# A change to a kernel

A Trainium2 kernel in raw Bass. Each change is traced through the code before it is run; then its result is given, and at the end why.

## The inputs

From the reference program:

~~~python
kernel_name = 'mk_gnn_resnorm_d2_gnn_r8_0d7f06'
~~~

The reference program's inputs, by name, type and shape:

~~~text
x: float32 [12500, 128]
src: int32 [212500]
dst: int32 [212500]
edge_attr_128: float32 [212500, 128]
L0_gnn_WQ: float32 [128, 128]
L0_gnn_WK: float32 [128, 128]
L0_gnn_WV: float32 [128, 128]
L0_gnn_WE: float32 [128, 128]
L0_gnn_bn_gamma: float32 [128]
L0_gnn_bn_beta: float32 [128]
L1_gnn_W: float32 [128, 128]
L1_gnn_att_src: float32 [128]
L1_gnn_att_dst: float32 [128]
L1_gnn_bias_gat: float32 [128]
L1_gnn_W1: float32 [128, 128]
L1_gnn_b1: float32 [128]
L1_gnn_g1: float32 [128]
L1_gnn_be1: float32 [128]
L1_gnn_W2: float32 [128, 128]
L1_gnn_b2: float32 [128]
L1_gnn_g2: float32 [128]
L1_gnn_be2: float32 [128]
~~~

## The kernel

This version passes the check below. Parts that the changes do not touch are left out, as marked.

~~~python
from contextlib import ExitStack
import concourse.bass as bass
from concourse import mybir
F32 = mybir.dt.float32
I32 = mybir.dt.int32
ALU = mybir.AluOpType
ACT = mybir.ActivationFunctionType
AX = mybir.AxisListType.X
P = 128
D = 128
H = 8
DH = D // H
N = 12500
E = 212500
G = 512
NG = -(-N // G)
NP = NG * G
T = G // P
NB = NP // P
CE = 512
# ... lines 21 to 27 stand in the diff
W = 64
SG = N // NG
ROW1 = 132
LAST = E - (NC - 1) * CE
FAR_ROW = 32
SHIFTS = N // W + 1
FAR = 1.0e6
MASKED = -1.0e30
NORM_EPS = 1e-5
# ... lines 37 to 42 stand in the diff
SM_EPS = 1e-16
ROW0 = 2 * D + H
SLOPE = 0.2
CLIP = 5.0
assert V % U == 0 and U == B and NG * SG == N and (NG - 5) % 4 == 0 and CR * CJ == NC and LAST <= P and NG % 2 == 1
WQ, WK, WV, WE, W1G, WM1, WM2 = range(7)
(GAMMA0, BETA0, ASRC, ADST, BGAT, B1, G1, BE1, B2, G2, BE2) = range(11)
class Steps:
    def __init__(self, eng, sem, start=0):
        self.eng, self.sem, self.start, self.n = eng, sem, start, 0
# ... lines 53 to 59 left out
    for sem in sems:
# ... lines 61 to 98 left out
def window_base(nc, eng, m, c, j):
    base = eng.value_load(m["base_row"][0:1, bass.ds(c, 1)], min_val=0, max_val=N - 1)
    return nc.s_assert_within(base + j * W, 0, N - 1, skip_runtime_bounds_check_because="j*64 is at most the chunk's "
                              "largest destination less base[c]")
def base_registers(eng, ctx, n, name):
    return [ctx.enter_context(eng.register(name=f"{name}{i}")) for i in range(n)]
def load_bases(eng, m, regs, c):
    eng.load(regs, m["base_row"][0:1, bass.ds(c, len(regs))])
def known_base(nc, eng, reg):
    return nc.s_assert_within(eng.snap(reg), 0, N - 1, skip_runtime_bounds_check_because="a chunk's base is one of its destinations")
def at(i, n):
    return bass.ds(i * n, n)
def row(ap, i):
    entry = ap[bass.ds(i, 1)]
# ... lines 113 to 115 left out
def landed(i, slot, each, slots):
    return before(i, slot, each, slots) + each
def build(nc, xt, xk, src_cols, dst_rows, dst_cols, edges, weights, vectors, out):
    with ExitStack() as ctx:
        def sb(name, shape, dt=F32):
            return ctx.enter_context(nc.sbuf_tensor(name, shape, dt))
# ... lines 122 to 128 stand in the diff
        m["x1t_table"] = dram("x1t_table", [P, NP])
        m["den_rows"] = dram("den_rows", [H, NP])
        m["inv_rows"] = dram("inv_rows", [H, NP])
        m["den_row1"] = dram("den_row1", [NP])
        m["inv_row1"] = dram("inv_row1", [NP])
        m["local_table"] = dram("local_table", [NC, CE])
        m["base_table"] = dram("base_table", [NC], I32)
        m["far_table"] = dram("far_table", [NC], I32)
        m["acc"] = sb("acc", [P, 2, NP])
# ... lines 138 to 141 left out
        m["ident"] = sb("ident", [P, P])
        m["iota"] = sb("iota", [P, W])
        m["shifts"] = sb("shifts", [P, SHIFTS])
        m["used"] = []
# ... lines 146 to 153 stand in the diff
        m["off"] = sb("off", [P, K, W])
        spare = m["pw"].rearrange("p b k w -> p (b k w)")
        m["rate"] = spare[:, 0:NB]
        m["both"] = spare[:, NB:3 * NB].rearrange("p (n a) -> p n a", a=2)
        m["self_logit"] = spare[:, 3 * NB:4 * NB]
        nodes0(nc, m, xt)
# ... lines 160 to 178 stand in the diff
        cols_i = acc[:, 0, 3 * CJ * CE:3 * CJ * CE + NC * K].bitcast(I32).rearrange("p (c k) -> p c k", k=K)
        nodes_x = acc[:, 1, :].rearrange("p (g k q) -> p g k q", k=T, q=P)
        base_f = sb("base_f", [P, CJ])
        base_i = sb("base_i", [P, CJ], I32)
        far_f = sb("far_f", [P, CJ])
        far_i = sb("far_i", [P, CJ], I32)
        base_all_i = sb("base_all_i", [P, NC], I32)
# ... lines 186 to 194 stand in the diff
        kv_in = m["rows_in"][0:U]
        local_in = [sem(f"local_in{u}") for u in range(4)]
        local_ready, local_stored, line_made = sem("local_ready"), sem("local_stored"), sem("line_made")
        hot_ready, hott_ready = sem("hot_ready"), sem("hott_ready")
        sums_out, turned = sem("sums_out"), sem("spread_and_turned")
        gated, scored = sem("gated"), sem("scored")
        line_split = sem("line_split")
        halves_made = sem("halves_made")
        weighed, valued, summed, added = sem("weighed"), sem("valued"), sem("summed"), sem("added")
# ... lines 204 to 209 stand in the diff
        halves = sb("halves", [P, W])
        kv = sb("kv_g", [P, U, K, ROW0])
        hot = sb("hot", [P, 4, K, W])
        hott = sb("hott", [P, 2, CE // 2])
        prod = sb("prod", [P, CE])
        score = sb("score", [P, 2, K * H])
# ... lines 216 to 222 stand in the diff
        block = ctx.enter_context(nc.Block())
        @block.sync
        def _(sp):
            sp.dma_start(rows_i, dst_rows.rearrange("(p j) e -> p j e", j=CJ)).then_inc(rows_in, 16)
            sp.dma_start(cols_i, dst_cols).then_inc(cols_in, 16)
            def load_src(first, i):
                sp.dma_start(idx[:, i], src_cols[:, bass.ds(first, B * K)]).then_inc(src_in[i], 16)
            def load_edges(c, u):
                sp.dma_start(eat[:, u % 4], edges[bass.ds(c, 1)].rearrange("a d e -> d (a e)")).then_inc(edge_in[u % 4], 16)
# ... lines 232 to 274 stand in the diff
                sp.wait_ge(turned, c + 1)
                if not (peeled and c + 4 >= NC):
                    load_local(c + 4, v)
                    load_edges(c + 4, v)
                    load_window(v, v)
                if v % B == 5 and not (peeled and c + 11 >= NC):
                    sp.wait_ge(kv_in[7], landed(c, v % U, 16 * K, U))
# ... lines 282 to 284 left out
        def _(pool):
            nc.gpsimd.memset(m["ident"][:], 0.0).then_inc(ident_zero, 1)
            pool.wait_ge(ident_zero, 1)
            nc.gpsimd.affine_select(out=m["ident"][:], in_=m["ident"][:], compare_op=ALU.not_equal, fill=1.0,
                                    base=0, pattern=[[-1, P]], channel_multiplier=1).then_inc(made, 1)
            nc.gpsimd.iota(m["iota"][:], pattern=[[1, W]], base=0, channel_multiplier=0,
                           allow_small_or_imprecise_dtypes=True).then_inc(made, 1)
            nc.gpsimd.iota(m["shifts"][:], pattern=[[W, SHIFTS]], base=0, channel_multiplier=0,
# ... lines 293 to 298 left out
            nc.gpsimd.memset(acc[:, 0], 0.0).then_inc(clear, 1)
            def gather(c, v, last=False):
                u, i = v % U, v // B
                if u == 0:
                    pool.wait_ge(src_in[i], landed(c, v, 16, V))
                alone(pool, m["passed"])
                for k in range(-(-LAST // P) if last else K):
                    nc.gpsimd.indirect_dma_start(
                        out=kv[:, u, k, 0:2 * D], out_offset=None, in_=m["kv_table"],
                        in_offset=bass.IndirectOffsetOnAxis(ap=idx[:, i, u * K + k:u * K + k + 1],
                                                            axis=0)).then_inc(kv_in[u], 16)
            for s in range(STAGES):
                pool.wait_ge(kv_stored[s], 16 * (-(-(NG - s) // STAGES)))
            for u in range(U):
                gather(u, u)
            def body(c, v, peeled):
                pool.wait_ge(summed, c + 1 + LEAD)
                gather(c + U, (v + U) % V, peeled and c + U == NC - 1)
            over_chunks(pool, body, NC - U, V)
            pool.wait_ge(made, 5)
            pool.wait_ge(clear, 1)
        @block.tensor
# ... lines 321 to 327 stand in the diff
                        pe.wait_ge(xk_in[piece], 16)
                if g >= 2:
                    pe.wait_ge(taken, 2 * g - 2)
                for k in range(T):
# ... lines 332 to 344 stand in the diff
                if not first:
# ... lines 346 to 352 stand in the diff
                        mm = nc.tensor.matmul(ps_q[:, b, half, at(j, D)], hott[at(half, W), b, at(j, P)], qw[at(half, W), u % 4],
                                              start=True, stop=True)
                if first:
                    mm.then_inc(turned, 1)
            def sum_up(c, u):
                b = u % 2
                pe.wait_ge(hot_ready, c + 1)
                pe.wait_ge(valued, c + 1)
                pe.wait_ge(sums_out, c - 1 + LEAD)
                for j in range(K // 2):
                    for half in range(2):
                        mm = nc.tensor.matmul(ps_sum[at(half, W), b, 0:D + H], hot[:, u % 4, half * 2 + j], kv[:, u, half * 2 + j, D:ROW0],
                                              start=(j == 0), stop=(j == K // 2 - 1))
                mm.then_inc(summed, 1)
            def turn_sums(c, u):
                b = u % 2
                pe.wait_ge(sums_out, c + 1 + LEAD)
                pe.wait_ge(added, c - 1 + LEAD)
# ... lines 371 to 390 stand in the diff
                if g >= STAGES:
                    act.wait_ge(kv_stored[g % STAGES], 16 * (g // STAGES))
                for half in range(2):
# ... lines 394 to 405 stand in the diff
                act.wait_ge(turned, c - 1 + LEAD)
                nc.scalar.copy(sums[:, b], ps_sum[:, b, 0:D + H]).then_inc(sums_out, 1)
            def weigh(c, u):
                act.wait_ge(scored, c + 1)
# ... lines 410 to 420 stand in the diff
            do = Steps(dve, step).ordered
            dve.wait_ge(rows_in, 16)
            do(nc.vector.tensor_copy(rows, rows_i))
            do(nc.vector.tensor_scalar(low, rows, 0.0, FAR, ALU.is_lt, ALU.mult))
# ... lines 425 to 428 left out
            do(nc.vector.tensor_tensor(far_f[0:CR, :], far_f[0:CR, :], base_f[0:CR, :], ALU.subtract))
            nc.vector.tensor_copy(far_i[0:CR, :], far_f[0:CR, :]).then_inc(base_ready, 1)
# ... lines 431 to 436 stand in the diff
            dve.wait_ge(base_back, 48)
            do(nc.vector.tensor_copy(base_all[:], base_all_i[:]))
# ... lines 439 to 446 left out
            do(nc.vector.tensor_scalar(fold[:], line[:], W - 0.5, float(W), ALU.is_gt, ALU.mult))
            nc.vector.tensor_tensor(line[:], line[:], fold[:], ALU.subtract).then_inc(line_split, 1)
            nc.vector.tensor_tensor(halves[:], m["ident"][:, 0:W], m["ident"][:, W:P], ALU.add).then_inc(halves_made, 1)
            lead(dve, [gated, added], LEAD)
            def one_hot(c, u):
                slots = m["dst_local"][:, bass.ds(c, 1), :].rearrange("p a k -> p (a k)")
                for k in range(K):
                    last = nc.vector.tensor_scalar(hot[:, u % 4, k], m["iota"][:], slots[:, k:k + 1], None, ALU.is_equal)
                last.then_inc(hot_ready, 1)
            def one_hot_turned(c, u):
                dve.wait_ge(local_in[u % 4], landed(c, u % 4, 32, 4))
                nc.vector.tensor_scalar(hott[:, u % 2], local[:, u % 4], line[:], None, ALU.is_equal).then_inc(hott_ready, 1)
            def attend(c, u):
                b = u % 2
                short = 16 * (K - -(-LAST // P)) if isinstance(c, int) and c == NC - 1 else 0
                dve.wait_ge(turned, c + 1)
                dve.wait_ge(kv_in[u], landed(c, u, 16 * K, U) - short)
                nc.vector.tensor_tensor(prod[:].rearrange("p (h k d) -> p h k d", h=2, d=D),
                                        ps_q[:, b].rearrange("p h (k d) -> p h k d", d=D),
                                        kv[:, u, :, 0:D].rearrange("p (h k) d -> p h k d", h=2), ALU.mult).then_inc(mult, 1)
                dve.wait_ge(mult, c * 2 + 1)
                halved = prod[:].rearrange("p (h e) -> p h e", h=2)
                nc.vector.tensor_tensor(halved, halved, ps_eh[:, b], ALU.mult).then_inc(gated, 1)
                dve.wait_ge(gated, c + 1 + LEAD)
                nc.vector.tensor_reduce(score[:, b], prod[:].rearrange("p (h d) -> p h d", d=DH), AX,
                                        ALU.add).then_inc(mult, 1)
                dve.wait_ge(mult, c * 2 + 2)
                nc.vector.tensor_scalar(score[:, b], score[:, b], CLIP, -CLIP, ALU.min, ALU.max).then_inc(scored, 1)
            def value(c, u):
                dve.wait_ge(weighed, c + 1)
                values = kv[:, u, :, D:2 * D].rearrange("p k (h d) -> p k h d", d=DH)
                nc.vector.tensor_tensor(values, values, ps_weights.unsqueeze(3).to_broadcast([P, K, H, DH]),
                                        ALU.mult).then_inc(valued, 1)
            bases = base_registers(dve, regs, U, "dve0_base")
            def add_up(c, u):
                b = u % 2
                window = acc[:, 0:2, bass.ds(known_base(nc, dve, bases[u]), W)]
                dve.wait_ge(turned, c + 1 + LEAD)
# ... lines 485 to 487 left out
            for c in range(3):
                one_hot(c, c)
# ... lines 490 to 501 stand in the diff
                if not (peeled and c + 1 >= NC):
                    attend(c + 1, (u + 1) % U)
                if not (peeled and c + 3 >= NC):
                    one_hot(c + 3, (u + 3) % U)
                    one_hot_turned(c + 3, (u + 3) % U)
                if not (peeled and c + 1 >= NC):
# ... lines 508 to 514 stand in the diff
        ps = lambda name, shape: ctx.enter_context(nc.psum_tensor(name, shape, F32))
        src_in, edge_in, kv_in = sem("far0_src_in"), sem("far0_edge_in"), sem("far0_kv_in")
        hot_ready, turned, copied = sem("far0_hot_ready"), sem("far0_turned"), sem("far0_copied")
        spread, scored, weighed = sem("far0_spread"), sem("far0_scored"), sem("far0_weighed")
# ... lines 519 to 524 stand in the diff
        hot = sb("far0_hot", [P, K, W])
# ... lines 526 to 531 stand in the diff
        def _(sp):
# ... lines 533 to 539 stand in the diff
        @block.gpsimd
        def _(pool):
            def body(c, j, visit):
                pool.wait_ge(src_in, visit * 16)
                alone(pool, m["passed"])
                for k in range(K):
                    nc.gpsimd.indirect_dma_start(
                        out=kv[:, k], out_offset=None, in_=m["kv_table"],
                        in_offset=bass.IndirectOffsetOnAxis(ap=idx[:, k:k + 1], axis=0)).then_inc(kv_in, 16)
            over_far_windows(pool, m, body)
        @block.tensor
        def _(pe):
            def body(c, j, visit):
                pe.wait_ge(edge_in, visit * 32)
# ... lines 554 to 561 stand in the diff
                    nc.tensor.matmul(ps_q[:, k], hott[:, at(k, P)], qw[:], start=True, stop=True)
                for k in range(K):
                    mm = nc.tensor.matmul(ps_eh[:, k], eat[:, at(k, P)], m["w"][:, WE], start=True, stop=True)
                mm.then_inc(spread, 1)
                pe.wait_ge(valued, visit)
                alone(pe, m["passed"])
                for k in range(K):
                    nc.tensor.matmul(ps_sum[:, 0:W], kv[:, k, D:2 * D], hot[:, k], start=(k == 0), stop=(k == K - 1))
                for k in range(K):
                    mm = nc.tensor.matmul(ps_sum[0:H, W:2 * W], pex[:, k], hot[:, k], start=(k == 0), stop=(k == K - 1))
                mm.then_inc(summed, 1)
            over_far_windows(pe, m, body)
        @block.scalar
# ... lines 575 to 581 stand in the diff
        @block.vector
        def _(dve):
            dve.sem_inc(step, 4)
            def body(c, j, visit):
                do = Steps(dve, step, visit * 4).ordered
                do(nc.vector.tensor_tensor(nodes[:], m["iota"][:], m["shifts"][:, bass.ds(j, 1)].to_broadcast([P, W]),
                                           ALU.add))
                nc.vector.tensor_tensor(hot[:], m["dst_local"][:, bass.ds(c, 1), :].rearrange("p a k -> p (a k)")
# ... lines 590 to 594 left out
                do(nc.vector.tensor_tensor(prod[:], ps_q[:], kv[:, :, 0:D], ALU.mult))
                do(nc.vector.tensor_tensor(prod[:], prod[:], ps_eh[:], ALU.mult))
                do(nc.vector.tensor_reduce(score[:], prod[:].rearrange("p k (h d) -> p (k h) d", d=DH), AX, ALU.add))
                nc.vector.tensor_scalar(score[:], score[:], CLIP, -CLIP, ALU.min, ALU.max).then_inc(scored, 1)
                dve.wait_ge(weighed, visit)
                values = kv[:, :, D:2 * D].rearrange("p k (h d) -> p k h d", d=DH)
                nc.vector.tensor_tensor(values, values, pex[:].unsqueeze(3).to_broadcast([P, K, H, DH]),
                                        ALU.mult).then_inc(valued, 1)
                base = window_base(nc, dve, m, c, j)
                window, weights = m["acc"][:, 0, bass.ds(base, W)], m["acc"][0:H, 1, bass.ds(base, W)]
                dve.wait_ge(summed, visit)
                nc.vector.tensor_tensor(weights, weights, ps_sum[0:H, W:2 * W], ALU.add).then_inc(added, 1)
                nc.vector.tensor_tensor(window, window, ps_sum[:, 0:W], ALU.add).then_inc(added, 1)
# ... lines 608 to 624 left out
def nodes0(nc, m, xt):
    with ExitStack() as ctx:
        done_with, m["used"] = m["used"], []
        sem = lambda name: counted(nc, ctx, m, name)
        sb = lambda name, shape, dt=F32: ctx.enter_context(nc.sbuf_tensor(name, shape, dt))
        ps = lambda name, shape: ctx.enter_context(nc.psum_tensor(name, shape, F32))
        xt_in = [sem(f"xt_in{piece}") for piece in range(len(PIECES))]
        prepared, wt_turned, wt_copied, wa_made, wa_ready = (sem("prepared"), sem("wt_turned"), sem("wt_copied"),
                                                             sem("wa_made"), sem("wa_ready"))
        den_out = [sem(f"den_out{piece}") for piece in range(len(DEN_PIECES))]
        inv_back = [sem(f"inv_back{piece}") for piece in range(len(DEN_PIECES))]
# ... lines 636 to 643 left out
        acc, third, vec, w = m["acc"], m["third"], m["vec"], m["w"]
        rate, both = m["rate"], m["both"]
# ... lines 646 to 648 left out
        mv, scale, shift = sb("bn_mv", [P, 2]), sb("bn_scale", [P, 1]), sb("bn_shift", [P, 1])
# ... lines 650 to 667 left out
        def _(sp):
            for piece in range(len(DEN_PIECES)):
                sp.dma_start(inv_part[piece], den_part[piece]).then_inc(den_out[piece], 16)
            for piece, (first, end) in enumerate(PIECES):
                sp.wait_ge(inv_back[piece], 16)
                sp.dma_start(third[:, first * G:end * G], xt[:, first * G:end * G]).then_inc(xt_in[piece], 16)
# ... lines 674 to 681 left out
        def _(pool):
            for piece, (first, end) in enumerate(PIECES):
                pool.wait_ge(xt_in[piece], 16)
# ... lines 685 to 690 left out
            def put_aside(g):
                pool.wait_ge(scaled, g + 1)
                nc.gpsimd.tensor_copy(both[:, at(g, T)], xl[:, g % 4, :, D:D + 2]).then_inc(aside, 1)
            for g in range(NG):
                pool.wait_ge(ln_var, g + 1)
                one_over_deviation(nc, rate[:, at(g, T)], lvar[:, g % 2], m["power"][:]).then_inc(ln_dev, 1)
# ... lines 697 to 702 left out
        def _(pe):
            nc.tensor.matmul(ps_wide[:, 0, 0:D], w[:, W1G], m["ident"][:], start=True, stop=True).then_inc(wt_turned, 1)
            def spread_inv(g):
                if g >= 2:
                    pe.wait_ge(divided, g - 1)
                nc.tensor.matmul(ps_wide[:, g % 2], heads[:], acc[0:H, 1, at(g, G)], start=True, stop=True).then_inc(inv_spread, 1)
# ... lines 709 to 711 left out
            for piece, (first, end) in enumerate(DEN_PIECES):
                pe.wait_ge(inv_back[piece], 16)
# ... lines 714 to 722 left out
            def variance(g):
# ... lines 724 to 726 left out
                for k in range(T):
                    mm = nc.tensor.matmul(ps_small[:, g % 2, k:k + 1], sq[:, g % 2, at(k, P)], over_d[:], start=True, stop=True)
                mm.then_inc(var_made, 1)
            def multiply(g):
# ... lines 731 to 733 left out
                for k in range(T):
                    mm = nc.tensor.matmul(ps_xl[:, g % 2 * T + k, 0:ROW1], third[:, at(g * T + k, P)], waug[:],
                                          start=True, stop=True)
                mm.then_inc(rows_made, 1)
# ... lines 738 to 749 left out
        def _(act):
            act.wait_ge(wt_turned, 1)
            nc.scalar.copy(w1gt[:], ps_wide[:, 0, 0:D]).then_inc(wt_copied, 1)
            for piece in range(len(DEN_PIECES)):
                act.wait_ge(inverted, piece + 1)
                act.dma_start(den_part[piece], inv_part[piece]).then_inc(inv_back[piece], 16)
            act.wait_ge(ct_ready, 1)
            for g in range(NG):
# ... lines 758 to 761 left out
                nc.scalar.activation(third[:, at(g, G)], ps_wide[:, g % 2], ACT.Identity, bias=ct[:]).then_inc(yc_ready, 1)
        @block.vector
        def _(dve):
            do = Steps(dve, h_step).ordered
            nc.vector.tensor_copy(heads[:].rearrange("p (b d) -> p b d", d=DH),
                                  m["ident"][0:H, 0:H].unsqueeze(2).to_broadcast([H, H, DH])).then_inc(heads_made, 1)
            nc.vector.memset(over_d[:], 1.0 / D).then_inc(prepared, 1)
            nc.vector.tensor_scalar(centre_w[:], m["ident"][:], 1.0 / D, None, ALU.subtract).then_inc(prepared, 1)
            do(nc.vector.memset(waug[:], 0.0))
            do(nc.vector.tensor_copy(waug[:, 0:D], w[:, W1G]))
            def invert(piece):
                dve.wait_ge(den_out[piece], 16)
                nc.vector.reciprocal(inv_part[piece], inv_part[piece]).then_inc(inverted, 1)
            def divide(g):
                part = acc[:, 0, at(g, G)]
                dve.wait_ge(inv_spread, g + 1)
                nc.vector.tensor_tensor(part, part, ps_wide[:, g % 2], ALU.mult).then_inc(divided, 1)
            def slice_stats(g):
                dve.wait_ge(h_ready, g + 1)
                nc.vector.bn_stats(stats[:, g], acc[:, 0, at(g, SG)]).then_inc(counted_slices, 1)
# ... lines 782 to 797 left out
            nc.vector.tensor_tensor(scale[:], dev[:], vec[:, GAMMA0:GAMMA0 + 1], ALU.mult).then_inc(scale_ready, 1)
# ... lines 799 to 804 left out
            def add_eps(g):
# ... lines 806 to 808 left out
                nc.vector.tensor_scalar(lvar[:, g % 2], ps_small[:, g % 2, 0:T], NORM_EPS, None, ALU.add).then_inc(ln_var, 1)
            def scale_rows(g):
# ... lines 811 to 815 left out
                nc.vector.tensor_tensor(xl[:, g % 4], ps_xl[:, at(g % 2, T), 0:ROW1],
                                        rate[:, at(g, T)].unsqueeze(2).to_broadcast([P, T, ROW1]), ALU.mult).then_inc(scaled, 1)
# ... lines 818 to 831 left out
def edges1(nc, m, src_cols):
    with ExitStack() as ctx:
        sem = lambda name: ctx.enter_context(nc.semaphore(name))
        sb = lambda name, shape, dt=F32: ctx.enter_context(nc.sbuf_tensor(name, shape, dt))
        ps = lambda name, shape: ctx.enter_context(nc.psum_tensor(name, shape, F32))
# ... lines 837 to 841 left out
        largest, turned, column = sem("largest"), sem("max_turned_and_spread"), sem("max_column")
# ... lines 843 to 864 left out
        ps_sum = ps("ps_sum1", [P, 2, CE // 2])
# ... lines 866 to 868 left out
        acc, third = m["acc"], m["third"]
        rate, both, self_logit = m["rate"], m["both"], m["self_logit"]
# ... lines 871 to 873 left out
        def _(sp):
            def load_src(first, i):
                sp.dma_start(idx[:, i], src_cols[:, bass.ds(first, B * K)]).then_inc(src_in[i], 16)
            bases = base_registers(sp, regs, U, "sp1_base")
            def load_window(u):
                base = known_base(nc, sp, bases[u])
                sp.dma_start(adw[:, u], m["ad_row"][bass.ds(base, W)].partition_broadcast(P)).then_inc(ad_in[u], 16)
# ... lines 881 to 886 left out
            sp.dma_start(m["x1t_table"][:, at(0, G)], x1t[:, 0]).then_inc(x1_stored[0], 16)
# ... lines 888 to 890 left out
            for g in range(1, NG):
                sp.wait_ge(x1_ready, g + 1)
                sp.dma_start(m["x1t_table"][:, at(g, G)], x1t[:, g]).then_inc(x1_stored[g // 5], 16)
            def body(c, u, peeled):
# ... lines 895 to 899 left out
                if u % B == 0 and not (peeled and c + 2 * B >= NC):
                    sp.wait_ge(xl_in[u + B - 1], landed(c, u, 16 * K, V) + past[u + B - 1])
# ... lines 902 to 923 left out
        def _(pe):
            lead(pe, [summed], LEAD)
            nc.tensor.matmul(ps_tops[0:NB, 0, 0:P], both[:, :, 1], m["ident"][:], start=True, stop=True).then_inc(ad_turned, 1)
            def spread_rate(g):
                if g >= 2:
                    pe.wait_ge(x1_ready, g - 1)
                for k in range(T):
                    mm = nc.tensor.matmul(ps_lg[:, g % 2, at(k, P)], rate[:, g * T + k:g * T + k + 1].to_broadcast([P, P]),
                                          m["ident"][:], start=True, stop=True)
                mm.then_inc(rate_spread, 1)
            def spread_self(g):
# ... lines 935 to 937 left out
                for k in range(T):
                    mm = nc.tensor.matmul(ps_lg[:, 2 + g % 2, at(k, P)],
# ... lines 940 to 958 left out
                nc.tensor.matmul(ps_top[0:W, u % 2, 0:P], top[:, u % 2], m["ident"][:], start=True, stop=True).then_inc(turned, 1)
            def spread_max(c, u):
                pe.wait_ge(column, c + 1)
                mm = nc.tensor.matmul(ps_max[:, u % 2, 0:W], col[:, u % 2:u % 2 + 1].to_broadcast([W, P]),
# ... lines 963 to 985 left out
        def _(act):
# ... lines 987 to 995 left out
            bases = base_registers(act, regs, V + 2, "act1_base")
            def weigh(c, u, j, first=False):
                b = u % 2
                base = known_base(nc, act, bases[j])
# ... lines 1000 to 1029 left out
        def _(dve):
# ... lines 1031 to 1074 left out
            bases = base_registers(dve, regs, U + 2, "dve1_base")
# ... lines 1076 to 1138 left out
def far_windows1(nc, m, src_cols):
    with ExitStack() as ctx:
        sem = lambda name: ctx.enter_context(nc.semaphore(name))
        sb = lambda name, shape, dt=F32: ctx.enter_context(nc.sbuf_tensor(name, shape, dt))
        ps = lambda name, shape: ctx.enter_context(nc.psum_tensor(name, shape, F32))
        ones_set = sem("far1_ones_set")
        src_in, ad_in, xl_in = sem("far1_src_in"), sem("far1_ad_in"), sem("far1_xl_in")
        summed_logit, largest, turned = sem("far1_summed_logit"), sem("far1_largest"), sem("far1_turned")
# ... lines 1147 to 1156 left out
        ps_top, ps_max, ps_sum = ps("far1_ps_top", [P, G]), ps("far1_ps_max", [P, G]), ps("far1_ps_sum", [P, CE])
        acc, third = m["acc"], m["third"]
        block = ctx.enter_context(nc.Block())
        @block.sync
        def _(sp):
            def body(c, j, visit):
                sp.dma_start(idx[:], src_cols[:, at(c, K)]).then_inc(src_in, 16)
                base = window_base(nc, sp, m, c, j)
# ... lines 1165 to 1178 left out
        def _(pe):
            pe.wait_ge(ones_set, 1)
            def body(c, j, visit):
                pe.wait_ge(largest, visit)
                alone(pe, m["passed"])
                nc.tensor.transpose(ps_top[0:W, 0:P], top[:], m["ident"][:]).then_inc(turned, 1)
                pe.wait_ge(column, visit)
                nc.tensor.matmul(ps_max[:, 0:W], col[:].to_broadcast([W, P]), m["ident"][0:W, 0:W],
                                 start=True, stop=True).then_inc(spread, 1)
# ... lines 1188 to 1190 left out
                for k in range(K):
                    mm = nc.tensor.matmul(ps_sum[:, W:2 * W], ones[:], pw[:, k], start=(k == 0), stop=(k == K - 1))
# ... lines 1193 to 1195 left out
        def _(act):
            def body(c, j, visit):
# ... lines 1198 to 1202 left out
                base = window_base(nc, act, m, c, j)
# ... lines 1204 to 1209 left out
        def _(dve):
            nc.vector.memset(ones[:], 1.0).then_inc(ones_set, 1)
            dve.sem_inc(step, 6)
            def body(c, j, visit):
# ... lines 1214 to 1225 left out
                base = window_base(nc, dve, m, c, j)
# ... lines 1227 to 1240 left out
def nodes1(nc, m, out):
    with ExitStack() as ctx:
        sem = lambda name: ctx.enter_context(nc.semaphore(name))
        sb = lambda name, shape, dt=F32: ctx.enter_context(nc.sbuf_tensor(name, shape, dt))
        ps = lambda name, shape: ctx.enter_context(nc.psum_tensor(name, shape, F32))
        acc, vec, w, third = m["acc"], m["vec"], m["w"], m["third"]
# ... lines 1247 to 1267 left out
        scale, shift, dev = sb("scale1", [P, 2]), sb("shift1", [P, 2]), sb("dev1", [P, 2])
# ... lines 1269 to 1304 left out
        def _(pe):
# ... lines 1306 to 1320 left out
            for g in range(NG):
# ... lines 1322 to 1327 left out
                for k in range(T):
                    nc.tensor.matmul(ps_y[:, g % 4, k], third[:, at(g * T + k, P)], centre2[:], start=True, stop=False)
                    mm = nc.tensor.matmul(ps_y[:, g % 4, k], r[:, g % 4, at(k, P)], centre1[:], start=False, stop=True)
                mm.then_inc(y_turned, 1)
        @block.scalar
        def _(act):
            def hidden(g):
                if g >= 4:
                    act.wait_ge(lin2, g - 3)
                nc.scalar.activation(r[:, g % 4, 0:SG], acc[:, 0, at(g, SG)], ACT.Relu, bias=shift[:, 0:1],
                                     scale=scale[:, 0:1]).then_inc(relu_ready, 1)
# ... lines 1339 to 1350 left out
            def last_relu(g):
                if g >= 4:
                    act.wait_ge(y_turned, g - 3)
                nc.scalar.activation(r[:, g % 4], acc[:, 1, at(g, G)], ACT.Relu, bias=shift[:, 1:2],
                                     scale=scale[:, 1:2]).then_inc(h_ready, 1)
# ... lines 1356 to 1371 left out
            nc.vector.tensor_scalar(centre1[:], m["ident"][:], 1.0 / D, None, ALU.subtract).then_inc(centres_made, 1)
            nc.vector.tensor_scalar(centre2[:], m["ident"][:], 1.0 / D, 2.0, ALU.subtract, ALU.mult).then_inc(centres_made, 1)
# ... lines 1374 to 1473 left out
~~~

## The check

Each version is built for the chip and then run in the instruction-level simulator with its race detector on. The run must end, and the outputs must be finite and agree with the reference within bounds. A version can fail by a data race, a semaphore race, a deadlock, NaN or inf, wrong values, a read of memory that it has not written, or a refusal by the build. The simulator fills memory that was never written with NaN and refuses most reads of bytes that still belong to an earlier tile.

## Change 1, to the kernel above

~~~diff
--- before.py
+++ after.py
@@ -21,7 +21,7 @@
 K = CE // P
 U, V = 8, 16
 B = 8
-STAGES = 3
+STAGES = 4
 NC = -(-(-(-E // CE)) // V) * V
 CR = 104
 CJ = NC // CR
@@ -37,6 +37,7 @@
 PIECES = ((0, 3), (3, 12), (12, NG))
 DEN_PIECES = ((0, 2), (2, 9), (9, 17), (17, NG))
 XK_PIECES = ((0, 2), (2, 6), (6, 11), (11, 18), (18, NG))
+CLEAR_PIECES = ((0, 8), (8, 15), (15, 20), (20, NG))
 LEAD = 2
 DMA_LEAD = 16
 ATTN_EPS = 1e-6
@@ -122,7 +123,6 @@
         def dram(name, shape, dt=F32):
             return nc.dram_tensor(name, shape, dt, kind="Internal").ap()
         m = {}
-        m["q_table"] = dram("q_table", [NP, D])
         m["kv_table"] = dram("kv_table", [NP, 2 * D])
         m["xl_table"] = dram("xl_table", [NP, ROW1])
         m["ad_row"] = dram("ad_row", [NP])
@@ -146,8 +146,8 @@
         m["passed"] = ctx.enter_context(nc.semaphore("passed"))
         m["rows_in"] = [ctx.enter_context(nc.semaphore(f"rows_in{i}")) for i in range(V)]
         m["power"] = sb("power", [P, T])
-        edges0(nc, m, xk, src_cols, dst_rows, dst_cols, edges, weights, vectors)
-        far_windows0(nc, m, src_cols, edges)
+        edges0(nc, m, xt, xk, src_cols, dst_rows, dst_cols, edges, weights, vectors)
+        far_windows0(nc, m, xt, src_cols, edges)
         m["third"] = sb("third", [P, NP])
         m["raw"] = sb("raw", [P, 4, K, W])
         m["pw"] = sb("pw", [P, 2, K, W])
@@ -160,19 +160,19 @@
         edges1(nc, m, src_cols)
         far_windows1(nc, m, src_cols)
         nodes1(nc, m, out)
-def edges0(nc, m, xk, src_cols, dst_rows, dst_cols, edges, weights, vectors):
+def edges0(nc, m, xt, xk, src_cols, dst_rows, dst_cols, edges, weights, vectors):
     with ExitStack() as ctx:
         sem = lambda name: counted(nc, ctx, m, name)
         sb = lambda name, shape, dt=F32: ctx.enter_context(nc.sbuf_tensor(name, shape, dt))
         ps = lambda name, shape: ctx.enter_context(nc.psum_tensor(name, shape, F32))
         acc = m["acc"]
-        weights_in, rows_in, cols_in = sem("weights_in"), sem("rows_in"), sem("cols_in")
+        kv_weights_in, weights_in, rows_in, cols_in = sem("kv_weights_in"), sem("weights_in"), sem("rows_in"), sem("cols_in")
         xk_in = [sem(f"xk_in{piece}") for piece in range(len(XK_PIECES))]
         base_ready, base_stored, base_back = sem("base_ready"), sem("base_stored"), sem("base_back")
         ident_zero, made, step, scratch_free = sem("ident_zero"), sem("made"), sem("pro_step"), sem("scratch_free")
         projected, taken = sem("projected"), sem("taken")
         kv_stored = [sem(f"kv_stored{s}") for s in range(STAGES)]
-        q_stored = [sem(f"q_stored{s}") for s in range(2)]
+        q_scaled, q_made, q_kept = sem("q_scaled"), sem("q_made"), sem("q_kept")
         rows = acc[0:CR, 0, 0:CJ * CE].rearrange("p (j e) -> p j e", e=CE)
         low = acc[0:CR, 0, CJ * CE:2 * CJ * CE].rearrange("p (j e) -> p j e", e=CE)
         rows_i = acc[0:CR, 0, 2 * CJ * CE:3 * CJ * CE].bitcast(I32).rearrange("p (j e) -> p j e", e=CE)
@@ -186,9 +186,7 @@
         base_all = sb("base_all", [P, NC])
         far_row = sb("far_row", [P, NC + 1])
         kv_out = sb("kv_out", [P, STAGES, T, 2 * D])
-        q_out = sb("q_out", [P, 2, T, D])
         kv_rows = m["kv_table"].rearrange("(g p k) d -> g p (k d)", k=T, p=P)
-        q_rows = m["q_table"].rearrange("(g p k) d -> g p (k d)", k=T, p=P)
         src_in = [sem(f"src_in{i}") for i in range(2)]
         edge_in = [sem(f"edge_in{u}") for u in range(4)]
         window_in = [sem(f"window_in{u}") for u in range(4)]
@@ -204,6 +202,7 @@
         mult, clear = sem("mult"), sem("cleared")
         idx = sb("idx", [P, 2, B * K], I32)
         eat = sb("eat", [P, 4, CE])
+        xw = sb("xw", [P, 4, W])
         qw = sb("qw", [P, 4, D])
         local = sb("local", [P, 4, CE // 2])
         line, fold = sb("line", [P, 1]), sb("fold", [P, 1])
@@ -216,7 +215,9 @@
         sums = sb("sums", [P, 2, D + H])
         ps_pair = ps("ps_pair", [P, 2, 2, CE])
         ps_eh, ps_q = ps_pair[:, :, :, 0:CE // 2], ps_pair[:, :, :, CE // 2:CE]
-        ps_sum = ps("ps_sum", [P, 2, CE // 2])
+        ps_sums = ps("ps_sum", [P, CE])
+        ps_sum = ps_sums[:, 0:2 * (D + H)].rearrange("p (b d) -> p b d", d=D + H)
+        ps_own = ps_sums[:, 2 * (D + H):2 * (D + H) + D]
         ps_turn = ps("ps_turn", [P, 2, CE])
         ps_weights = ps("ps_weights", [P, CE])[:, 0:K * H].rearrange("p (k h) -> p k h", h=H)
         regs = ctx.enter_context(ExitStack())
@@ -232,43 +233,43 @@
             bases = base_registers(sp, regs, V, "sp0_base")
             def load_window(u, j):
                 base = known_base(nc, sp, bases[j])
-                for half in range(2):
-                    sp.dma_start(qw[at(half, W), u % 4], m["q_table"][bass.ds(base, W), :]).then_inc(window_in[u % 4], 16)
+                sp.dma_start(xw[:, u % 4], xt[:, bass.ds(base, W)]).then_inc(window_in[u % 4], 16)
             def load_local(c, u):
                 for half in range(2):
                     sp.dma_start(local[at(half, W), u % 4], m["local_table"][bass.ds(c, 1), at(half, CE // 2)]
                                  .partition_broadcast(W)).then_inc(local_in[u % 4], 16)
             load_src(0, 0)
             load_src(B * K, 1)
+            def store_kv(g):
+                sp.wait_ge(taken, 2 * g + 2)
+                sp.dma_start(kv_rows[g], kv_out[:, g % STAGES].rearrange("p k d -> p (k d)")).then_inc(kv_stored[g % STAGES], 16)
+            for g in range(3):
+                store_kv(g)
             sp.wait_ge(base_ready, 1)
             sp.dma_start(m["base_table"].rearrange("(p j) -> p j", j=CJ), base_i[0:CR, :]).then_inc(base_stored, 16)
             sp.dma_start(m["far_table"].rearrange("(p j) -> p j", j=CJ), far_i[0:CR, :]).then_inc(base_stored, 16)
-            def store_kv(g):
-                sp.wait_ge(taken, 2 * g + 2)
-                sp.dma_start(kv_rows[g], kv_out[:, g % STAGES].rearrange("p k d -> p (k d)")).then_inc(kv_stored[g % STAGES], 16)
+            for g in range(3, 6):
+                store_kv(g)
             sp.wait_ge(local_ready, 1)
             sp.dma_start(m["local_table"].rearrange("(p j) e -> p j e", j=CJ), low).then_inc(local_stored, 16)
-            for g in range(6):
+            for g in range(6, 9):
                 store_kv(g)
             sp.wait_ge(base_stored, 32)
             sp.dma_start(m["base_row"][0:1, 0:NC], m["base_table"].unsqueeze(0)).then_inc(base_back, 16)
             sp.dma_start(m["base_row"][FAR_ROW:FAR_ROW + 1, 0:NC], m["far_table"].unsqueeze(0)).then_inc(base_back, 16)
             sp.dma_start(base_all_i[:], m["base_table"].partition_broadcast(P)).then_inc(base_back, 16)
-            for g in range(6, NG):
+            for g in range(9, NG - 4):
+                store_kv(g)
+            sp.wait_ge(base_back, 48)
+            load_bases(sp, m, bases[0:4], 0)
+            for u in range(4):
+                load_window(u, u)
+            for g in range(NG - 4, NG):
                 store_kv(g)
             sp.wait_ge(local_stored, 16)
             for u in range(4):
                 load_local(u, u)
                 load_edges(u, u)
-            for g in range(NG):
-                sp.wait_ge(taken, 2 * NG + g + 1)
-                sp.dma_start(q_rows[g], q_out[:, g % 2].rearrange("p k d -> p (k d)")).then_inc(q_stored[g % 2], 16)
-            sp.wait_ge(base_back, 48)
-            for s in range(2):
-                sp.wait_ge(q_stored[s], 16 * ((NG + 1 - s) // 2))
-            load_bases(sp, m, bases[0:4], 0)
-            for u in range(4):
-                load_window(u, u)
             def body(c, v, peeled):
                 if v == 0:
                     load_bases(sp, m, bases[0:V - 4] if peeled else bases, c + 4)
@@ -321,7 +322,7 @@
         def _(pe):
             lead(pe, [summed], LEAD)
             wkv = m["w"][:, WK:WV + 1, :].rearrange("p a d -> p (a d)")
-            pe.wait_ge(weights_in, 32)
+            pe.wait_ge(kv_weights_in, 16)
             for g in range(NG):
                 for piece, (first, end) in enumerate(XK_PIECES):
                     if g == first:
@@ -332,13 +333,17 @@
                     mm = nc.tensor.matmul(ps_pair[:, g % 2, k // 2, at(k % 2, 2 * D)], nodes_x[:, g, k], wkv, start=True, stop=True)
                     if k % 2 == 1:
                         mm.then_inc(projected, 1)
-            for g in range(NG):
-                pe.wait_ge(taken, 2 * NG - 2 + g // 2 * 2 if g < 4 else 2 * NG + g - 3)
-                for k in range(T):
-                    mm = nc.tensor.matmul(ps_pair[:, 1 - g % 4 // 2, g % 2, at(k, D)], nodes_x[:, g, k], m["w"][:, WQ], start=True, stop=True)
-                mm.then_inc(projected, 1)
             pe.wait_ge(made, 5)
-            pe.wait_ge(taken, 3 * NG)
+            pe.wait_ge(weights_in, 48)
+            pe.wait_ge(q_scaled, 1)
+            pe.wait_ge(taken, 2 * NG)
+            def make_q(c, u):
+                pe.wait_ge(window_in[u % 4], landed(c, u % 4, 16, 4))
+                if not (isinstance(c, int) and c == 0):
+                    pe.wait_ge(q_kept, c)
+                for half in range(2):
+                    mm = nc.tensor.matmul(ps_own[at(half, W)], xw[:, u % 4], m["w"][:, WQ], start=True, stop=True)
+                mm.then_inc(q_made, 1)
             def spread_out(c, u, first=False):
                 b = u % 2
                 pe.wait_ge(edge_in[u % 4], landed(c, u % 4, 16, 4))
@@ -346,7 +351,7 @@
                     pe.wait_ge(gated, c - 1 + LEAD)
                 for k in range(K):
                     nc.tensor.matmul(ps_eh[:, b, k // 2, at(k % 2, D)], eat[:, u % 4, at(k, P)], m["w"][:, WE], start=True, stop=True)
-                pe.wait_ge(window_in[u % 4], landed(c, u % 4, 32, 4))
+                pe.wait_ge(q_kept, c + 1)
                 pe.wait_ge(hott_ready, c + 1)
                 for j in range(K // 2):
                     for half in range(2):
@@ -371,20 +376,27 @@
                 nc.tensor.matmul(ps_turn[:, b, 0:W], sums[:, b, 0:D], halves[:], start=True, stop=True)
                 nc.tensor.matmul(ps_turn[0:H, b, W:2 * W], sums[:, b, D:D + H], halves[:],
                                  start=True, stop=True).then_inc(turned, 1)
+            for c in range(3):
+                make_q(c, c)
             pe.wait_ge(halves_made, 1)
             spread_out(0, 0, True)
             spread_out(1, 1, True)
             def body(c, u, peeled):
                 sum_up(c, u)
+                if not (peeled and c + 3 >= NC):
+                    make_q(c + 3, (u + 3) % U)
                 if not (peeled and c + 2 >= NC):
                     spread_out(c + 2, (u + 2) % U)
                 turn_sums(c, u)
             over_chunks(pe, body, NC, U)
         @block.scalar
         def _(act):
-            act.dma_start(m["w"][:], weights).then_inc(weights_in, 16)
+            act.dma_start(m["w"][:, WK:WV + 1], weights[:, WK:WV + 1]).then_inc(kv_weights_in, 16)
             for piece, (first, end) in enumerate(XK_PIECES):
                 act.dma_start(acc[:, 1, first * G:end * G], xk[:, first * G:end * G]).then_inc(xk_in[piece], 16)
+                if piece == 1:
+                    act.dma_start(m["w"][:, WQ], weights[:, WQ]).then_inc(weights_in, 16)
+                    act.dma_start(m["w"][:, WE:], weights[:, WE:]).then_inc(weights_in, 16)
             act.dma_start(m["vec"][:], vectors).then_inc(weights_in, 16)
             lead(act, [sums_out], LEAD)
             for g in range(NG):
@@ -394,12 +406,6 @@
                     act.wait_ge(projected, 2 * g + half + 1)
                     nc.scalar.activation(kv_out[:, g % STAGES, 2 * half:2 * half + 2].rearrange("p k d -> p (k d)"),
                                          ps_pair[:, g % 2, half], ACT.Identity).then_inc(taken, 1)
-            for g in range(NG):
-                if g >= 2:
-                    act.wait_ge(q_stored[g % 2], 16 * (g // 2))
-                act.wait_ge(projected, 2 * NG + g + 1)
-                nc.scalar.activation(q_out[:, g % 2].rearrange("p k d -> p (k d)"), ps_pair[:, 1 - g % 4 // 2, g % 2],
-                                     ACT.Identity, scale=DH ** -0.5).then_inc(taken, 1)
             def keep_sums(c, u):
                 b = u % 2
                 act.wait_ge(summed, c + 1 + LEAD)
@@ -410,11 +416,18 @@
                 scores = score[:, u % 2].rearrange("p (k h) -> p k h", h=H)
                 nc.scalar.activation(kv[:, u, :, 2 * D:ROW0], scores, ACT.Exp)
                 nc.scalar.activation(ps_weights, scores, ACT.Exp).then_inc(weighed, 1)
+            def keep_q(c, u):
+                act.wait_ge(q_made, c + 1)
+                nc.scalar.copy(qw[:, u % 4], ps_own).then_inc(q_kept, 1)
+            for c in range(3):
+                keep_q(c, c)
             weigh(0, 0)
             def body(c, u, peeled):
                 keep_sums(c, u)
                 if not (peeled and c + 1 >= NC):
                     weigh(c + 1, (u + 1) % U)
+                if not (peeled and c + 3 >= NC):
+                    keep_q(c + 3, (u + 3) % U)
             over_chunks(act, body, NC, U)
         @block.vector
         def _(dve):
@@ -431,6 +444,8 @@
             dve.wait_ge(base_ready, 1)
             nc.vector.tensor_tensor(low, rows, base_f[0:CR, :].unsqueeze(2).to_broadcast([CR, CJ, CE]),
                                     ALU.subtract).then_inc(local_ready, 1)
+            dve.wait_ge(weights_in, 48)
+            nc.vector.tensor_scalar(m["w"][:, WQ], m["w"][:, WQ], DH ** -0.5, None, ALU.mult).then_inc(q_scaled, 1)
             dve.wait_ge(cols_in, 16)
             do(nc.vector.tensor_copy(m["dst_local"][:], cols_i))
             dve.sem_inc(scratch_free, 1)
@@ -490,12 +505,13 @@
             dve.wait_ge(line_split, 1)
             one_hot_turned(0, 0)
             one_hot_turned(1, 1)
-            dve.wait_ge(projected, 3 * NG)
-            nc.vector.memset(acc[:, 1], ATTN_EPS).then_inc(clear, 1)
+            for first, end in CLEAR_PIECES:
+                dve.wait_ge(projected, 2 * end)
+                nc.vector.memset(acc[:, 1, first * G:end * G], ATTN_EPS).then_inc(clear, 1)
             attend(0, 0)
             one_hot_turned(2, 2)
             value(0, 0)
-            dve.wait_ge(clear, 2)
+            dve.wait_ge(clear, 1 + len(CLEAR_PIECES))
             def body(c, u, peeled):
                 if u == 0:
                     load_bases(dve, m, bases, c)
@@ -508,7 +524,7 @@
                     value(c + 1, (u + 1) % U)
                 add_up(c, u)
             over_chunks(dve, body, NC, U)
-def far_windows0(nc, m, src_cols, edges):
+def far_windows0(nc, m, xt, src_cols, edges):
     with ExitStack() as ctx:
         sem = lambda name: counted(nc, ctx, m, name)
         sb = lambda name, shape, dt=F32: ctx.enter_context(nc.sbuf_tensor(name, shape, dt))
@@ -519,6 +535,7 @@
         valued, summed, added, step = sem("far0_valued"), sem("far0_summed"), sem("far0_added"), sem("far0_step")
         idx = sb("far0_idx", [P, K], I32)
         eat = sb("far0_eat", [P, CE])
+        xw = sb("far0_xw", [P, W])
         qw = sb("far0_qw", [W, D])
         kv = sb("far0_kv", [P, K, 2 * D])
         nodes = sb("far0_nodes", [P, W])
@@ -526,6 +543,7 @@
         hott = sb("far0_hott", [W, CE])
         prod, score, pex = sb("far0_prod", [P, K, D]), sb("far0_score", [P, K * H]), sb("far0_pex", [P, K, H])
         ps_hott = ps("far0_ps_hott", [P, CE])
+        ps_own = ps("far0_ps_own", [P, CE])
         ps_eh, ps_q, ps_sum = ps("far0_ps_eh", [P, K, D]), ps("far0_ps_q", [P, K, D]), ps("far0_ps_sum", [P, CE])
         block = ctx.enter_context(nc.Block())
         @block.sync
@@ -533,7 +551,7 @@
             def body(c, j, visit):
                 sp.dma_start(idx[:], src_cols[:, at(c, K)]).then_inc(src_in, 16)
                 base = window_base(nc, sp, m, c, j)
-                sp.dma_start(qw[:], m["q_table"][bass.ds(base, W), :]).then_inc(edge_in, 16)
+                sp.dma_start(xw[:], xt[:, bass.ds(base, W)]).then_inc(edge_in, 16)
                 sp.dma_start(eat[:], edges[bass.ds(c, 1)].rearrange("a d e -> d (a e)")).then_inc(edge_in, 16)
                 sp.wait_ge(added, visit * 2)
             over_far_windows(sp, m, body)
@@ -554,8 +572,8 @@
                 pe.wait_ge(hot_ready, visit)
                 alone(pe, m["passed"])
                 for k in range(K):
-                    mm = nc.tensor.transpose(ps_hott[0:W, at(k, P)], hot[:, k], m["ident"][:])
-                mm.then_inc(turned, 1)
+                    nc.tensor.transpose(ps_hott[0:W, at(k, P)], hot[:, k], m["ident"][:])
+                nc.tensor.matmul(ps_own[0:W, 0:D], xw[:], m["w"][:, WQ], start=True, stop=True).then_inc(turned, 1)
                 pe.wait_ge(copied, visit)
                 alone(pe, m["passed"])
                 for k in range(K):
@@ -575,7 +593,8 @@
         def _(act):
             def body(c, j, visit):
                 act.wait_ge(turned, visit)
-                nc.scalar.copy(hott[:], ps_hott[0:W, :]).then_inc(copied, 1)
+                nc.scalar.copy(hott[:], ps_hott[0:W, :])
+                nc.scalar.copy(qw[:], ps_own[0:W, 0:D]).then_inc(copied, 1)
                 act.wait_ge(scored, visit)
                 nc.scalar.activation(pex[:].rearrange("p k h -> p (k h)"), score[:], ACT.Exp).then_inc(weighed, 1)
             over_far_windows(act, m, body)
~~~

### Trace

1. Hunks in order.
- `STAGES` 3→4 resizes `kv_out` and `kv_stored`. `CLEAR_PIECES` is added, and `q_table`, `q_out` and `q_stored` are removed.
- `xt` is passed to both stage-0 functions. `kv_weights_in`, `q_scaled`, `q_made` and `q_kept` are new semaphores.
- `xw` [P,4,64] is added. `ps_sums` [P,512] now holds `ps_sum` (columns 0..271) and `ps_own` (272..399).
- SP: windows now load `xt` columns, and the stores are regrouped.
- PE: `make_q` replaces the q projection. ACT: split weight loads and `keep_q`. DVE: scales WQ and clears `acc[:, 1]` in four pieces.
- Far windows: `far0_xw`, a `far0_ps_own` bank, and q made per visit.

2. Numbers: NC=416, CJ=4, LAST=20, NG=25. `kv_out` grows by 4*256*4 = 4096 bytes per partition and `q_out` gives back 2*4*128*4 = 4096. `xw` adds 1024. Growth is small, so no full sum is needed. PSUM in edges0: `ps_pair` 4 banks, `ps_sums` 1, `ps_turn` 2, `ps_weights` 1, which makes 8. It fits with nothing spare. The far block has five banks.

3. Weights. K and V arrive under `kv_weights_in` 16, before `wkv` is used. WQ, `WE:` and `vec` raise `weights_in` to 48, and both PE and DVE wait for 48, the full total. `WE:` covers indices 3 to 6. DVE scales WQ and PE waits `q_scaled, 1`. The old factor was `DH ** -0.5` on q, so moving it to the weight is the same product. The far block reads the scaled WQ too and applies no second factor.

4. Is `xt` in node order and wide enough? nodes0 loads `xt[:, first * G:end * G]` up to NP = 12800, aligned with the columns of `acc`, which windows also address by base. The base is at most 12499, plus 64 is under 12800. `make_q` forms `xw.T @ WQ`, giving 64 nodes by 128 per half, the same rows that `qw` held before.

5. kv staging. ACT at g=4 waits `kv_stored[0]` 16, met by store 0. At g=7 it needs store 3, which SP issues after `base_ready`; that needs only `rows_in`. `local_ready` follows on DVE with no wait on ACT compute. `base_back` follows nine stores, and the windows load before the last four stores, so nothing circles. Pool waits for 7, 6, 6 and 6 stores over four semaphores; the sum is 25.

6. Clearing. A group gives two `projected` increments, so `projected >= 16` frees groups 0..7, and the last piece waits 50, the total after the q loop was removed. The later xk pieces write other columns. `clear` ends at 1+4 = 5, as waited.

7. Prologue q, by hand. `make_q(0)` waits `window_in[0]` 16. `keep_q(0)` waits `q_made` 1 and copies `ps_own`. `make_q(1)` waits `q_kept` 1 and `make_q(2)` waits 2. `spread_out(0)` and `spread_out(1)` wait `q_kept` 1 and 2. These are in order and cannot deadlock.

8. Slot reuse. `keep_q(c+3)` overwrites `qw[(c+3)%4]`, last read by `spread_out(c-1)` in PE body c-3, ahead of `make_q(c+3)`. Matmuls finish in program order, so `q_made` covers it. `xw[c%4]` is reloaded after `turned >= c+1`, which follows `make_q(c)`. At c=100, PE needs window 103, loaded by SP body 99 after `turned >= 100`, reached by `turn_sums(97)`. At c=412 the last `make_q` is 415; after that the peeled guard stops it.

9. Can `ps_own` disturb an accumulation? `make_q` uses `start=True` in the bank of `ps_sum`, clearing its bits. `sum_up(c)` has finished both j=0 and j=1 before `make_q(c+3)` issues, so no group is open. The sums stay right.

10. Who else touches that bank at the same time? After `sum_up(c)` raises `summed`, ACT's `keep_sums(c)` reads `ps_sum[:, b]`. PE goes straight to `make_q(c+3)`, whose waits are `window_in` and `q_kept >= c+3`. That `q_kept` value comes from `keep_q(c+2)`, in ACT body c-1, before `keep_sums(c)`. For c=0 it is the prologue's `keep_q(2)`, already done. So PE writes columns 272..399 on all 128 partitions while ACT reads columns 0..135 of the same bank, and no semaphore orders the pair. The wait `sums_out >= c+1+LEAD` stands in `turn_sums(c)`, after `make_q(c+3)`.

11. Was this already so? Before, the next PE write to the bank was `sum_up(c+1)`, behind `turn_sums(c)` and its wait for `keep_sums(c)`. That order closed the bank; the inserted call goes in front of it.

12. A second pair: `keep_q(c+3)` reads `ps_own` after `weigh(c+1)` on ACT. PE's `sum_up(c+1)` waits `hot_ready`, `valued >= c+2` and `sums_out >= c+2`. `valued` c+2 follows from `weigh(c+1)`, but nothing waits for `q_kept` c+4. `spread_out(c+2)` asks only c+3. So `sum_up(c+1)` may write the bank during that read. The bytes are disjoint; the bank and quadrants are the same. By the Trainium skill's page "PSUM — Partial Sum Buffer", a TensorE write and a ScalarE access on one bank and quadrant collide even on disjoint columns, and must be guarded by bank.

13. Far block. `edge_in` 32 covers `xw` and `eat`. PE writes `far0_ps_own` in its own bank after the transposes; `turned` on the last matmul covers all, since matmuls complete in order. ACT copies `hott`, then `qw`, and the single increment sits on the second copy; ScalarE's queue is strict FIFO. Operands are legal: K=128, M=64, output at partition 0.

14. Weighing. Values, counts and progress come out right. The fault is the shared bank: `make_q(3)` against `keep_sums(0)` in the first body, then `sum_up(1)` against `keep_q(3)`, and so on for every chunk with a later window. The first pair starts from the same event, so overlap is expected and not just possible. The remaining doubt is whether the detector judges by bank or by bytes. The forecast is a PSUM bank conflict reported as a data race.

Verdict before the run: it fails with a data race (chance of passing: 32 in 100).

### Result

The version failed with a data race.

~~~text
PsumBankConflict: PSUM bank conflict (core 0): Activation READ(ps_sum) and the earlier PE WRITE(ps_sum) both use PSUM bank 4, partitions 0-31, and nothing orders them: the earlier instruction is PE instruction #127 and engine Activation is only synchronized with PE instructions through #126.
Prior Instruction I-1591 :  PE Matmult wait:S[q_kept]>=R[PE_tmp_1588] out=[dt.float32@ps_sum_set+272:[[512, 64], [1, 128]]] in=[dt.float32@w_set:[[896, 128], [1, 128]], dt.float32@xw_set+192:[[256, 128], [1, 64]]] start_tensor_calc=True stop_tensor_calc=True tile_size=(128, 64) tile_position=(0, 0) 
Current Instruction I-2159 : ACT TensorCopy wait:S[spread_and_turned]>=R[Activation_tmp_2156] out=[dt.float32@sums_set:[[272, 128], [1, 136]]] in=[dt.float32@ps_sum_set:[[512, 128], [1, 136]]]  update:S[sums_out]++1
~~~

## Why change 1 failed

Another version passed the same check. Against the failing version:

~~~diff
--- before.py
+++ after.py
@@ -339,7 +339,7 @@
             pe.wait_ge(taken, 2 * NG)
             def make_q(c, u):
                 pe.wait_ge(window_in[u % 4], landed(c, u % 4, 16, 4))
-                if not (isinstance(c, int) and c == 0):
+                if isinstance(c, int) and 0 < c < 3:
                     pe.wait_ge(q_kept, c)
                 for half in range(2):
                     mm = nc.tensor.matmul(ps_own[at(half, W)], xw[:, u % 4], m["w"][:, WQ], start=True, stop=True)
@@ -364,6 +364,7 @@
                 pe.wait_ge(hot_ready, c + 1)
                 pe.wait_ge(valued, c + 1)
                 pe.wait_ge(sums_out, c - 1 + LEAD)
+                pe.wait_ge(q_kept, min(c + 3, NC) if isinstance(c, int) else c + 3)
                 for j in range(K // 2):
                     for half in range(2):
                         mm = nc.tensor.matmul(ps_sum[at(half, W), b, 0:D + H], hot[:, u % 4, half * 2 + j], kv[:, u, half * 2 + j, D:ROW0],
@@ -383,11 +384,11 @@
             spread_out(1, 1, True)
             def body(c, u, peeled):
                 sum_up(c, u)
-                if not (peeled and c + 3 >= NC):
-                    make_q(c + 3, (u + 3) % U)
                 if not (peeled and c + 2 >= NC):
                     spread_out(c + 2, (u + 2) % U)
                 turn_sums(c, u)
+                if not (peeled and c + 3 >= NC):
+                    make_q(c + 3, (u + 3) % U)
             over_chunks(pe, body, NC, U)
         @block.scalar
         def _(act):
~~~

`make_q(c + 3)` follows `sum_up(c)` in PE's body and writes `ps_own`, columns 272..399 of the bank that also holds `ps_sum`. The last matmul of `sum_up(c)` raises `summed`, which releases `keep_sums(c)` on ACT to read columns 0..135 for even c and 136..271 for odd c.

The only waits of `make_q` are `window_in` and `q_kept >= c + 3`, and `keep_q(c+2)` meets the latter before `keep_sums(c)`. The message matches: `xw_set+192` is slot 3, and the read and the `sums` output both start at slot 0. The matmuls issued up to the end of `sum_up(0)` number 100 + 6 + 16 + 4 = 126, so PE #126 is its last matmul and #127 is the first of `make_q(3)`. The pair is `make_q(3)` against `keep_sums(0)`: #126 is ordered with ACT, #127 is not. The bytes are disjoint.

The deciding rule is the Trainium skill's PSUM page: accesses by two engines are guarded by bank and quadrant, not by address. The message applies it.

In the repair, `make_q` comes after `turn_sums`, whose `sums_out >= c + 1 + LEAD` says `keep_sums(c)` is done. The new `q_kept` wait in `sum_up` orders the opposite pair. These are real orderings, a cure. In the older passing kernel the next write to this bank, `sum_up(c+1)`, stood behind that same `sums_out` wait.

A chip would be harmed if the accesses overlap: the page measured collisions at disjoint columns, an error status and mostly wrong reads. This kernel was not run on a chip.

The trace in hindsight. Step 10 decided it, with the bank rule cited in step 12; step 11 named the earlier protection. Its columns 0..135 hold only for even c, since odd c reads 136..271 of the same bank; the argument is unchanged. 

The result settles the doubt left in step 14: between two engines in PSUM, the detector judges by bank and quadrant and not by bytes.

Step 12's second fault, `sum_up(c+1)` against `keep_q(c+3)`, is real by the printed waits but is not named by the message. The passing version does not have it: `sum_up(c+1)` there waits for `q_kept` c+4, capped at `NC`. Step 5 rested partly on left-out lines for what `base_ready` needs, and step 4 inferred the width of `xt` from its use in `nodes0`.

To carry over. When a new matmul output is packed into a PSUM bank that another engine already reads, check both directions by bank: the new write against the old read, and the next old write against the read of the new columns.
